# A change to a kernel

A Trainium2 kernel in raw Bass for eight cores. Each change is traced through the code before it is run; then its result is given, and at the end why.

## The inputs

From the reference program:

~~~python
kernel_name = 'mk_adaln_d1_jaxref_1024_5a232f'
~~~

The reference program's inputs, by name, type and shape, before any split over the cores:

~~~text
L0_attn_x: float32 [8, 4096, 1024]
L0_attn_norm1_w: float32 [1024]
L0_attn_norm1_b: float32 [1024]
L0_attn_wq: float32 [1024, 1024]
L0_attn_bq: float32 [1024]
L0_attn_wk: float32 [1024, 1024]
L0_attn_bk: float32 [1024]
L0_attn_wv: float32 [1024, 1024]
L0_attn_bv: float32 [1024]
L0_attn_wg: float32 [1024, 1024]
L0_attn_bg: float32 [1024]
L0_attn_wo: float32 [1024, 1024]
L0_attn_bo: float32 [1024]
L0_attn_gn_w: float32 [1024]
L0_attn_gn_b: float32 [1024]
L0_attn_norm2_w: float32 [1024]
L0_attn_norm2_b: float32 [1024]
L0_attn_w_in: float32 [1024, 5460]
L0_attn_b_in: float32 [5460]
L0_attn_w_out: float32 [2730, 1024]
L0_attn_b_out: float32 [1024]
L0_ffn_gamma1: float32 [1024]
L0_ffn_Wq: float32 [1024, 1024]
L0_ffn_bq: float32 [1024]
L0_ffn_Wdown: float32 [1024, 64]
L0_ffn_bdown: float32 [64]
L0_ffn_Wup: float32 [64, 2048]
L0_ffn_bup: float32 [2048]
L0_ffn_Wo: float32 [1024, 1024]
L0_ffn_bo: float32 [1024]
L0_ffn_gamma2: float32 [1024]
L0_ffn_Wg: float32 [1024, 8]
L0_ffn_bg: float32 [8]
L0_ffn_We: float32 [8, 1024, 1024]
L0_c: float32 [8, 1024]
L0_wmod: float32 [1024, 6144]
~~~

## The kernel

This version passes the check below. Parts that the changes do not touch are left out, as marked.

~~~python
import contextlib
import numpy as np
import concourse.bass as bass
import concourse.mybir as mybir
from concourse.bass_utils import run_bass_kernel_spmd
F32 = mybir.dt.float32
BF16 = mybir.dt.bfloat16
AF = mybir.ActivationFunctionType
ALU = mybir.AluOpType
AXL = mybir.AxisListType
D = 1024
NCH = 8
H = 16
HD = 64
T = 4096
TT = 256
NT = T // TT
CB = 128
NHID = 2730
NPD = 2816
NPC = 22
EPS1 = 1e-5
EPSR = 1e-6
# ... lines 24 to 52 left out
    wu, wg = w_in[:, :NHID], w_in[:, NHID:]
# ... lines 54 to 69 left out
        self.engine = engine
        return self
    def go(self, ins, name):
        ins.then_inc(self.sems[name], 1)
        self.count[name] = self.count.get(name, 0) + 1
        self.name = name
# ... lines 76 to 80 left out
def build(nc):
# ... lines 82 to 86 left out
    W_h = {k: din(k, [D, D]) for k in ("wq", "wk", "wv", "wg", "wo")}
    winp_h = din("winp", [D, 2 * NPD])
    woutp_h = din("woutp", [NPD, D])
    fWq_h = din("fWq", [D, D])
    fWdown_h = din("fWdown", [D, HD])
    fWup_h = din("fWup", [HD, 3 * D])
    fWo_h = din("fWo", [D, D])
    fWg_h = din("fWg", [D, 8])
    fWe_h = din("fWe", [8, D, D])
# ... lines 96 to 110 left out
    xf_s = dsc("xf_s", [T, D])
    MODS = ("sa", "A", "ga", "sb", "B", "gb")
    mod_s = dsc("mod_s", [6, 128, D])
    class Semaphores(dict):
        part = "s"
        def __missing__(self, name):
            self[name] = nc.alloc_semaphore(name=self.part + "_" + name)
            return self[name]
    S = Semaphores()
    dve_turn, act_turn, pool_turn = InTurn(S), InTurn(S), InTurn(S)
    def next_part(name):
        nc.clear_and_free_semaphores(list(S.values()))
        nc.all_engine_barrier()
        S.clear()
        S.part = name
        for turn in (dve_turn, act_turn, pool_turn):
            turn.count.clear()
    big = contextlib.ExitStack()
    def sb(name, shape, dt, stack):
        return stack.enter_context(nc.sbuf_tensor(name, list(shape), dt))
    NSUB = T // 128
    identb = sb("identb", [128, 128], BF16, big)
# ... lines 133 to 135 left out
    browA = sb("browA", [128, D], BF16, big)
    browB = sb("browB", [64, D], BF16, big)
# ... lines 138 to 147 stand in the diff
    GBLK = sb("GBLK", [128, 8], F32, wst)
    mods = {k: sb("mod_" + k, [128, D], F32, wst) for k in ("sa", "A")}
# ... lines 150 to 167 left out
    def s_sync(e):
# ... lines 169 to 175 left out
        for k in FMV:
            e.dma_start(out=fm(k)[:], in_=fmv_h[k]).then_inc(S["small"], 16)
# ... lines 178 to 185 left out
        e.wait_ge(S["modst"], 16 * 4)
# ... lines 187 to 193 stand in the diff
            e.dma_start(out=dst[:], in_=src).then_inc(S["w_ld"], 16)
        e.wait_ge(S["w_ld"], 16 * 9)
    def s_act(e):
        do = act_turn.on(e)
        e.wait_ge(S["cvec"], 16)
        do(e.activation(out=siluc[:], in_=c_sb[:], func=AF.Silu), "siluc")
        for s in range(3):
            strip_load(e, s, 4, 8, "stripA")
        for s in range(12):
            e.wait_ge(S["mod_mm"], s + 1)
            k = MODS[s // 2]
            do.go(e.activation(out=mods[k][:, 512 * (s % 2):512 * (s % 2 + 1)], in_=pb[s % 4][:],
                               func=AF.Identity,
                               bias=np.float32(1.0 if k in ("A", "B") else 0.0)), "modE")
# ... lines 208 to 210 left out
        do = dve_turn.on(e)
        e.wait_ge(S["siluc"], 1)
        do(e.tensor_copy(out=crep[:].rearrange("p (k m) -> p k m", m=128),
                         in_=siluc[:].unsqueeze(2).broadcast_to([128, 8, 128])), "crep")
# ... lines 215 to 227 left out
        do(e.tensor_scalar_mul(out=fm("bq")[:], in0=fm("bq")[:], scalar1=0.125), "va")
        do(e.tensor_scalar_mul(out=fm("f_bq")[:], in0=fm("f_bq")[:], scalar1=0.125), "va")
# ... lines 230 to 262 left out
    hrs = [sb("r_hrs%d" % i, [128, D], BF16, p1s) for i in range(2)]
    xnT = [sb("r_xnT%d" % i, [128, NCH * TT], BF16, p1s) for i in range(2)]
    qf, kf, gf = ([sb("r_%s%d" % (k, i), [128, NCH * TT], BF16, p1s) for i in range(2)]
                  for k in ("qf", "kf", "gf"))
    vt = [sb("r_vt%d" % i, [128, D], BF16, p1s) for i in range(3)]
# ... lines 268 to 272 left out
    sqb = sb("r_sqb", [128, D], F32, p1s)
    gnb = sb("r_gnb", [128, D], BF16, p1s)
    wf = sb("r_wf", [128, D], BF16, p1s)
    bst = sb("r_bst", [128, 12], F32, p1s)
# ... lines 277 to 283 stand in the diff
    sub_ok = lambda n: 0 <= n < NSUB
    tile_ok = lambda tau: 0 <= tau < NT
    ring_of, ring_wo, places = [], [], 0
    for s in SLOTS:
        tau, k = tiled(s)
        if tile_ok(tau):
# ... lines 290 to 302 stand in the diff
            if sub_ok(n):
# ... lines 304 to 312 left out
        for i in range(NH):
            e.wait_ge(S["xbst%d" % i], 16 * (NSUB // NH))
    def p1_pe(e):
# ... lines 316 to 337 left out
        def norm_transposes(tau):
            s = 2 * tau - 3
            for b in range(2):
                if b == 0 and sub_ok(s - 2):
                    e.wait_ge(S["gTE"], 8 * (s - 1))
# ... lines 343 to 352 left out
                tr.then_inc(S["xT"], 1)
        def project_fm(tau, key, base, groups):
            xv = tv(xnT[tau % 2])
            e.wait_ge(S["xTE"], 8 * (tau + 1))
            for j in groups:
                bank = ring_bank(("pE", 28 * tau + base + j + 1))
                for kc in range(NCH):
                    mm = e.matmul(bank[:, 0:TT], wv_[key][:, kc, 128 * j:128 * (j + 1)], xv[:, kc, :],
                                  start=(kc == 0), stop=(kc == NCH - 1))
                mm.then_inc(S["pj"], 1)
        def project_v(tau):
            xv = tv(xnT[tau % 2])
            for i in range(4):
                b, hf = i // 2, i % 2
                bank = ring_bank(("pE", 28 * tau + 16 + i + 1))
                for kc in range(NCH):
                    e.matmul(bank[:, 0:512], xv[:, kc, 128 * b:128 * (b + 1)],
                             wv_["wv"][:, kc, 512 * hf:512 * (hf + 1)], start=(kc == 0), stop=False)
                e.matmul(bank[:, 0:512], sel_rows("bv"), bias_rows("bv", hf),
                         start=False, stop=True).then_inc(S["pj"], 1)
        def key_transposes(s):
            e.wait_ge(S["xTE"], 8 * min((s + 1) // 2 + 1, NT))
            if s:
                e.wait_ge(S["G"], s)
            for j in range(NCH):
                tr = e.transpose(pb[4][:].bitcast(BF16)[:, 128 * j:128 * (j + 1)],
                                 tv(kf[s // 2 % 2])[:, j, 128 * (s % 2):128 * (s % 2 + 1)], identb[:])
            tr.then_inc(S["kT"], 1)
        def output(n):
            w = wf[:].rearrange("p (c t) -> p c t", t=128)
            e.wait_ge(S["gt"], n + 1)
            for hf in range(2):
# ... lines 385 to 388 left out
                e.matmul(bank[:, 0:512], sel_rows("bo"), bias_rows("bo", hf),
                         start=False, stop=True).then_inc(S["wo"], 1)
        def gate_transposes(n):
            e.wait_ge(S["gn"], n + 1)
            if n:
                e.wait_ge(S["gTE"], 8 * n)
            e.wait_ge(S["xTE"], 8 * min(n // 2 + 2, NT))
            for c in range(NCH):
                tr = e.transpose(pb[5][:].bitcast(BF16)[:, 128 * c:128 * (c + 1)],
                                 gnb[:, 128 * c:128 * (c + 1)], identb[:])
            tr.then_inc(S["gT"], 1)
        def retention(s):
            v = vt[s % 3][:]
            e.wait_ge(S["sp"], 4 * s + 4)
            e.wait_ge(S["qt"], s + 1)
# ... lines 404 to 407 left out
            for j in range(NCH):
# ... lines 409 to 415 left out
                                  start=False, stop=(hh == 1))
                if j % 4 == 3:
                    mm.then_inc(S["I"], 1)
            e.wait_ge(S["kd"], s + 1)
            e.wait_ge(S["xTE"], 8 * min((s + 1) // 2 + 1, NT))
            for j in range(NCH):
                for hh in range(2):
                    o = 128 * j + 64 * hh
                    mm = e.matmul(pb[4][64 * hh:64 * (hh + 1), 64 * j:64 * (j + 1)], Kd[:, o:o + 64],
                                  v[:, o:o + 64], start=True, stop=True, tile_position=(0, 64 * hh))
            mm.then_inc(S["GU"], 1)
        e.wait_ge(S["zero"], 1)
        for s in SLOTS:
# ... lines 429 to 436 left out
            if sub_ok(s):
# ... lines 438 to 450 stand in the diff
                retention(s)
    def p1_act(e):
        do = act_turn.on(e)
        pe_group = {}
        def evict(out, n, func, **kw):
            g = pe_group["n"] = pe_group.get("n", 0) + 1
            e.wait_ge(S["pj"], g)
            bank = pb[2 + ring_of[g - 1] % 2]
            do.go(e.activation(out=out, in_=bank[:, 0:n], func=func, **kw), "pE")
# ... lines 460 to 465 stand in the diff
                var = m.rearrange("p (a b) -> p a b", b=2)[:, :, 1]
                if sub_ok(n + 1):
# ... lines 468 to 472 left out
            if sub_ok(n):
                do(e.activation(out=sm1[:], in_=m[:, 0:1], func=AF.Copy, scale=m[:, 1:2]), "aa")
                do(e.activation(out=sm1[:], in_=sm1[:], func=AF.Copy, scale=np.float32(-1.0)), "aa")
                if n >= 2:
# ... lines 477 to 520 stand in the diff
                for hh in range(2):
# ... lines 522 to 525 left out
            for j in range(NCH):
                if tile_ok(tau):
                    if k == 0:
                        evict(tv(kf[p])[:, j, :], TT, AF.Identity, bias=fm("bk")[:, j:j + 1])
                    else:
# ... lines 531 to 547 stand in the diff
        do(e.memset(mv[:], 1.0), "va")
        do(e.memset(Gbd[:], 0.0), "zero")
        def masked(s, half):
            for hh in range(2):
                o = 128 * (8 * hh + 4 * half)
                e.wait_ge(S["St"], 4 * s + 2 * half + 2)
                do.go(e.tensor_tensor(out=spt[:, o:o + 512], in0=pb[hh][:], in1=DTc[:, o:o + 512],
                                      op=ALU.mult), "sp")
        for s in SLOTS:
            n = s - 1
            if sub_ok(n):
# ... lines 559 to 563 left out
                e.wait_ge(S["GU"], n + 1)
# ... lines 565 to 570 left out
            if sub_ok(n):
# ... lines 572 to 576 left out
                e.wait_ge(S["gq"], 2 * n + 2)
# ... lines 578 to 639 left out
            if sub_ok(n):
                for hf in range(2):
                    e.wait_ge(S["wo"], 2 * n + hf + 1)
# ... lines 643 to 646 left out
            if sub_ok(n):
# ... lines 648 to 650 left out
                                  in_=xs[n % 2][:, 512 * hf:512 * (hf + 1)]), "va")
# ... lines 652 to 659 stand in the diff
    p1s.close()
# ... lines 661 to 669 stand in the diff
    nr2 = [sb("nr2_%d" % i, [128, D], BF16, p2s) for i in range(4)]
# ... lines 671 to 675 left out
    bst2 = sb("bst2", [128, 12], F32, p2s)
# ... lines 677 to 683 stand in the diff
    def p2_sync(e):
# ... lines 685 to 712 left out
# ... lines 713 to 724 stand in the diff
                if f == 0:
                    e.wait_ge(S["nrm"], 4 * (t + 1))
                if 4 * t + f >= 2:
                    e.wait_ge(S["xTE"], 2 * (4 * t + f - 1))
# ... lines 729 to 733 left out
                tr.then_inc(S["xT"], 1)
        def output(t, i):
            n = 4 * t + i
            if i == 0:
                e.wait_ge(S["sv"], NPC * (t + 1))
            if n == 0:
                e.wait_ge(S["wout"], 16)
            for hf in range(2):
# ... lines 742 to 747 left out
                e.matmul(bank[:, 0:512], sel_rows("b_out"), bias_rows("b_out", hf),
                         start=False, stop=True).then_inc(S["wo"], 1)
        norm_transposes(0, range(4))
        for t in range(NT2):
            e.wait_ge(S["xTE"], 8 * (t + 1))
# ... lines 753 to 765 stand in the diff
# ... lines 766 to 771 left out
    def p2_act(e):
        do = act_turn.on(e)
# ... lines 774 to 780 left out
        def norm_out(t):
            if t:
                e.wait_ge(S["uv"], 2 * NPC * t)
            for f in range(4):
                e.wait_ge(S["xT"], 4 * t + f + 1)
                for c in range(2):
                    ch = 2 * f + c
                    do.go(e.activation(out=xt2v[:, ch, :],
                                       in_=pb[4 + f % 2][:].bitcast(BF16)[:, 512 * c:512 * (c + 1)],
                                       func=AF.Identity, scale=fm("w2")[:, ch:ch + 1],
                                       bias=fm("b2")[:, ch:ch + 1]), "xTE")
        rstd(0)
        norm_out(0)
        for t in range(NT2):
            for j in range(NPC):
                m = NPC * t + j
                e.wait_ge(S["uv"], 2 * m + 1)
                if m >= 2:
                    e.wait_ge(S["sv"], m - 1)
                do.go(e.activation(out=su2[m % 2][:], in_=pb[2 * (j % 2)][:, 0:TT2], func=AF.Silu,
                                   bias=fm("cuv")[:, 2 * j:2 * j + 1]), "su")
# ... lines 802 to 805 left out
    def p2_dve(e):
        do = dve_turn.on(e)
# ... lines 808 to 827 left out
        for t in range(NT2):
            if t:
                e.wait_ge(S["wo"], 8 * t)
            for j in range(NPC):
                m = NPC * t + j
                e.wait_ge(S["uv"], 2 * m + 2)
# ... lines 834 to 841 left out
            for h in range(8 * t, 8 * t + 8):
# ... lines 843 to 846 left out
                e.wait_ge(S["wo"], h + 1)
# ... lines 848 to 851 left out
    with nc.Block() as blk:
# ... lines 853 to 856 left out
        blk.tensor(p2_pe)
# ... lines 858 to 886 stand in the diff
    ln3 = sb("ln3", [128, 8], F32, p3s)
    rstd3 = sb("rstd3", [128, 4], F32, p3s)
# ... lines 889 to 938 stand in the diff
                for kc in range(NCH):
# ... lines 940 to 947 stand in the diff
                    mm = e.matmul(pb[2 + n % 2][:, 0:TT], wqv[:, kc, 128 * j:128 * (j + 1)],
                                  hv[:, kc, :], start=(kc == 0), stop=(kc == NCH - 1))
                mm.then_inc(S["pj3"], 1)
                n += 1
                for kind in range(3):
                    e.wait_ge(S["pE3"], max(n - 1, 33 * tau + 1))
                    e.matmul(pb[2 + n % 2][:, 0:TT],
                             fWu_sb[:, D * kind + 128 * j:D * kind + 128 * (j + 1)], z_bf[:],
                             start=True, stop=True).then_inc(S["pj3"], 1)
                    n += 1
        def value_transposes(tau):
# ... lines 959 to 969 stand in the diff
# ... lines 970 to 983 left out
        def values(s):
# ... lines 985 to 991 stand in the diff
                vo = 128 * (8 * (s % 2) + g)
                for par in range(2):
                    for sw in range(2):
                        vc, pc = vo + 64 * (par ^ sw), 64 * (8 * par + g) + 32 * sw
                        for q4 in range(4):
                            rows = slice(32 * q4, 32 * (q4 + 1))
                            mm = e.matmul(pb[4 + q4][64 * par:64 * (par + 1), 32 * g:32 * (g + 1)],
                                          v[rows, vc:vc + 64], p[rows, pc:pc + 32],
                                          start=(sw == 0), stop=(sw == 1),
                                          tile_position=(32 * q4, 64 * par))
# ... lines 1002 to 1055 stand in the diff
                                   scale=np.float32(0.125), bias=fm("f_bq")[:, j:j + 1]), "pE3")
                n += 1
                for kind in range(3):
                    e.wait_ge(S["pj3"], n + 1)
                    dst = vv3[:, :, j] if kind == 2 else kv3[:, :, kind, j]
                    do.go(e.activation(out=dst, in_=quads(pb[2 + n % 2]), func=AF.Identity,
                                       bias=fm("f_bup")[:, 8 * kind + j:8 * kind + j + 1]), "pE3")
                    n += 1
        def values_out(tau):
            if tau >= 2:
                e.wait_ge(S["O3"], 8 * (tau - 1))
            for b in range(2):
                e.wait_ge(S["vT3"], 2 * tau + b + 1)
                do.go(e.activation(out=VT[tau % 2][:, D * b:D * (b + 1)],
                                   in_=pb[4 + 3 * b][:].bitcast(BF16)[:, 0:D], func=AF.Copy), "vTE3")
# ... lines 1071 to 1092 stand in the diff
                do(e.activation(out=rho3[:, i:i + 1], in_=ln3[:, i:i + 1], func=AF.Exp,
# ... lines 1094 to 1103 stand in the diff
                                bias=np.float32(EPS1)), "aa")
                do.go(e.activation(out=rstd3[:, i:i + 1], in_=ln3[:, 4 + i:5 + i], func=AF.Exp,
                                   scale=np.float32(-0.5)), "rs3")
    def p3_dve(e):
        do = dve_turn.on(e)
        e.wait_ge(S["k3"], 16 * 4)
# ... lines 1110 to 1116 stand in the diff
                    e.wait_ge(S["O3"], 4 * n + 4)
# ... lines 1118 to 1120 left out
            if 0 <= s < NSUB:
# ... lines 1122 to 1127 left out
                do(e.reduce_max(out=smx[:, 0:16], in_=Smv, axis=AXL.X), "va")
# ... lines 1129 to 1152 stand in the diff
                e.wait_ge(S["exp3"], s + 1)
                do(e.reduce_sum(out=smx[:, 16:32], in_=Smv, axis=AXL.X), "va")
                do(e.reciprocal(out=smx[:, 32:48], in_=smx[:, 16:32]), "va")
                do(e.tensor_tensor(out=Pmv, in0=Smv,
                                   in1=smx[:, 32:48].unsqueeze(2).broadcast_to([128, 16, 64]),
# ... lines 1158 to 1166 stand in the diff
                    do(e.bn_stats(out=bst[:, 6 * hf:6 * (hf + 1)],
# ... lines 1168 to 1186 stand in the diff
        blk.vector(p3_dve)
        blk.scalar(p3_act)
        blk.tensor(p3_pe)
# ... lines 1190 to 1197 stand in the diff
    x14 = [sb("x14_%d" % i, [128, D], F32, p4s) for i in range(2)]
# ... lines 1199 to 1205 left out
    g4 = sb("g4", [128, 16], F32, p4s)
# ... lines 1207 to 1213 stand in the diff
        e.dma_start(out=bgrep[:], in_=fbgrep_h).then_inc(S["k4"], 16)
# ... lines 1215 to 1288 left out
        do = act_turn.on(e)
# ... lines 1290 to 1316 left out
        do = dve_turn.on(e)
# ... lines 1318 to 1349 left out
        do = pool_turn.on(e)
# ... lines 1351 to 1387 left out
        wq=g("L0_attn_wq"), wk=g("L0_attn_wk"), wv=g("L0_attn_wv"),
        wg=g("L0_attn_wg"), wo=g("L0_attn_wo"),
        winp=wp, woutp=woutp,
# ... lines 1391 to 1418 left out
~~~

## The check

Each version is built for the chip and then run in the instruction-level simulator with its race detector on. The run must end, and the outputs must be finite and agree with the reference within bounds. A version can fail by a data race, a semaphore race, a deadlock, NaN or inf, wrong values, a read of memory that it has not written, or a refusal by the build. The simulator fills memory that was never written with NaN and refuses most reads of bytes that still belong to an earlier tile.

## Change 1, to the kernel above

~~~diff
--- before.py
+++ after.py
@@ -138,10 +138,15 @@
     brows = {"bv": (browA, 0), "bo": (browA, 64), "b_out": (browB, 0)}
     sel_rows = lambda k: onesel[brows[k][1]:brows[k][1] + 64, :]
     bias_rows = lambda k, hf: brows[k][0][brows[k][1]:brows[k][1] + 64, 512 * hf:512 * (hf + 1)]
+    wbig = sb("wbig", [128, 4 * NCH * D], BF16, big)
+    region = [wbig[:, NCH * D * i:NCH * D * (i + 1)] for i in range(4)]
+    ahead = {k: nc.alloc_semaphore(name="ahead_" + k) for k in
+             ["w3"] + ["winp%d" % i for i in range(11)]}
     pb = [big.enter_context(nc.psum_tensor(f"pb{i}", [128, 512], F32)) for i in range(8)]
     fm = lambda k: fmt[k]
     wst = contextlib.ExitStack()
-    wsb = {k: sb("w_" + k, [128, NCH * D], BF16, wst) for k in W_h}
+    wsb = {k: region[i] for i, k in enumerate(("wq", "wk", "wv", "wg"))}
+    wsb["wo"] = sb("w_wo", [128, NCH * D], BF16, wst)[:]
     DTc = sb("sb_DTc", [128, H * 128], BF16, wst)
     GROWc = sb("sb_GROWc", [128, 8 * 128], BF16, wst)
     GCOLW = sb("sb_GCOLW", [128, D], BF16, wst)
@@ -187,7 +192,7 @@
         e.wait_ge(S["small"], 16 * (2 + len(FMV)))
     def s_pool(e):
         for k in ("wq", "wk", "wv", "wg", "wo"):
-            e.dma_start(out=wsb[k][:].rearrange("p (c n) -> p c n", n=D),
+            e.dma_start(out=wsb[k].rearrange("p (c n) -> p c n", n=D),
                         in_=W_h[k].rearrange("(c p) n -> p c n", p=128)).then_inc(S["w_ld"], 16)
         for dst, src in ((DTc, cons_h["DTc"]), (GROWc, cons_h["GROWc"]), (GCOLW, cons_h["GCOLWc"]),
                          (identb, cons_h["identc"])):
@@ -277,7 +282,7 @@
     mv = sb("r_mv", [128, 2 * 4], F32, p1s)
     sm1 = sb("r_sm1", [128, 1], F32, p1s)
     gst = sb("r_gst", [128, 6 * 16], F32, p1s)
-    wv_ = {k: wsb[k][:].rearrange("p (c n) -> p c n", n=D) for k in wsb}
+    wv_ = {k: wsb[k].rearrange("p (c n) -> p c n", n=D) for k in wsb}
     tv = lambda t: t[:].rearrange("p (c t) -> p c t", t=TT)
     SLOTS = range(-7, NSUB + 3)
     tiled = lambda s: (s // 2 + 1, s % 2)
@@ -290,13 +295,12 @@
             n = 8 if k == 0 else 4
             ring_of += range(places, places + n)
             places += n
-        for hf in range(2):
-            if tile_ok(tau):
-                ring_of += range(places, places + 4)
-                places += 4
-            if hf == 0 and sub_ok(s - 2):
-                ring_wo += range(places, places + 2)
-                places += 2
+        if tile_ok(tau):
+            ring_of += range(places, places + 8)
+            places += 8
+        if sub_ok(s - 2):
+            ring_wo += range(places, places + 2)
+            places += 2
     def p1_sync(e):
         for s in SLOTS:
             n = s + 7
@@ -438,13 +442,11 @@
                 key_transposes(s)
                 scores(s, 1)
             if tile_ok(tau):
-                project_fm(tau, *(("wk", 8) if k == 0 else ("wg", 20)), range(4))
+                project_fm(tau, *(("wk", 8) if k == 0 else ("wg", 20)), range(NCH))
             if k == 1 and tile_ok(tau + 1):
                 norm_transposes(tau + 1)
             if sub_ok(s - 2):
                 output(s - 2)
-            if tile_ok(tau):
-                project_fm(tau, *(("wk", 8) if k == 0 else ("wg", 20)), range(4, NCH))
             if sub_ok(s - 1):
                 gate_transposes(s - 1)
             if sub_ok(s):
@@ -460,6 +462,34 @@
         for s in SLOTS:
             tau, k = tiled(s)
             p = tau % 2
+            if tile_ok(tau) and tau >= 2:
+                if k == 0:
+                    e.wait_ge(S["St"], 8 * (tau - 1))
+                    e.wait_ge(S["qt"], 2 * (tau - 1))
+                    e.wait_ge(S["kT"], 2 * (tau - 1))
+                else:
+                    e.wait_ge(S["GU"], 2 * tau - 1)
+            for j in range(NCH):
+                if tile_ok(tau) and k == 0:
+                    evict(tv(qf[p])[:, j, :], TT, AF.Identity, scale=np.float32(0.125),
+                          bias=fm("bq")[:, j:j + 1])
+                if tile_ok(tau) and k == 1 and j % 2 == 1:
+                    i = j // 2
+                    evict(vt[(2 * tau + i // 2) % 3][:, 512 * (i % 2):512 * (i % 2 + 1)], 512, AF.Copy)
+                n = s - 1
+                if sub_ok(n) and j == 3:
+                    if n:
+                        e.wait_ge(S["gn"], n)
+                    for hf in range(2):
+                        e.wait_ge(S["gs"], 2 * n + hf + 1)
+                        do.go(e.activation(out=sqb[:, 512 * hf:512 * (hf + 1)], in_=pb[6 + hf][:],
+                                           func=AF.Square), "gq")
+                if sub_ok(n) and j == 6:
+                    e.wait_ge(S["gv"], n + 1)
+                    do(e.activation(out=gst[:, 48:64], in_=gst[:, 48:64], func=AF.Ln,
+                                    bias=np.float32(EPS1)), "aa")
+                    do.go(e.activation(out=gst[:, 64:80], in_=gst[:, 48:64], func=AF.Exp,
+                                       scale=np.float32(-0.5)), "gr")
             n = s + 4
             m = mv[:, 4 * ((s - 1) % 2):4 * ((s - 1) % 2 + 1)]
             if sub_ok(n) or sub_ok(n + 1):
@@ -477,44 +507,6 @@
                     e.wait_ge(S["xT"], 2 * (n // 2))
                 do(e.activation(out=hrs[n % 2][:], in_=hs[n % NH][:], func=AF.Identity,
                                 scale=m[:, 1:2], bias=sm1[:]), "n2")
-            if tile_ok(tau) and tau >= 2:
-                if k == 0:
-                    e.wait_ge(S["St"], 8 * (tau - 1))
-                    e.wait_ge(S["qt"], 2 * (tau - 1))
-                    e.wait_ge(S["kT"], 2 * (tau - 1))
-                else:
-                    e.wait_ge(S["GU"], 2 * tau - 1)
-            for j in range(NCH):
-                if tile_ok(tau) and k == 0:
-                    evict(tv(qf[p])[:, j, :], TT, AF.Identity, scale=np.float32(0.125),
-                          bias=fm("bq")[:, j:j + 1])
-                if tile_ok(tau) and k == 1 and j % 2 == 1:
-                    i = j // 2
-                    evict(vt[(2 * tau + i // 2) % 3][:, 512 * (i % 2):512 * (i % 2 + 1)], 512, AF.Copy)
-                n = s - 2
-                if sub_ok(n):
-                    if j == 0:
-                        e.wait_ge(S["gT"], n + 1)
-                        if n:
-                            e.wait_ge(S["wo"], 2 * n)
-                    do.go(e.activation(out=wf[:, 128 * j:128 * (j + 1)],
-                                       in_=pb[5][:].bitcast(BF16)[:, 128 * j:128 * (j + 1)],
-                                       func=AF.Identity, scale=fm("gnw")[:, j:j + 1],
-                                       bias=fm("gnb")[:, j:j + 1]), "gTE")
-                n = s - 1
-                if sub_ok(n) and j == 3:
-                    if n:
-                        e.wait_ge(S["gn"], n)
-                    for hf in range(2):
-                        e.wait_ge(S["gs"], 2 * n + hf + 1)
-                        do.go(e.activation(out=sqb[:, 512 * hf:512 * (hf + 1)], in_=pb[6 + hf][:],
-                                           func=AF.Square), "gq")
-                if sub_ok(n) and j == 6:
-                    e.wait_ge(S["gv"], n + 1)
-                    do(e.activation(out=gst[:, 48:64], in_=gst[:, 48:64], func=AF.Ln,
-                                    bias=np.float32(EPS1)), "aa")
-                    do.go(e.activation(out=gst[:, 64:80], in_=gst[:, 48:64], func=AF.Exp,
-                                       scale=np.float32(-0.5)), "gr")
             n = s - 1
             if sub_ok(n) and n + 1 < NSUB:
                 e.wait_ge(S["G"], n + 1)
@@ -531,17 +523,27 @@
                         if j == 0 and tau >= 2:
                             e.wait_ge(S["gt"], 2 * (tau - 1))
                         evict(tv(gf[p])[:, j, :], TT, AF.Silu, bias=fm("bg")[:, j:j + 1])
-                if j == 3 and k == 1 and tile_ok(tau + 1):
-                    xv = tv(xnT[(tau + 1) % 2])
-                    if tau >= 1:
-                        e.wait_ge(S["pj"], 28 * tau)
-                    for b in range(2):
-                        e.wait_ge(S["xT"], 2 * (tau + 1) + b + 1)
-                        for c in range(4):
-                            do.go(e.activation(out=xv[:, 4 * b + c, :],
-                                               in_=pb[5 - b][:].bitcast(BF16)[:, 256 * c:256 * (c + 1)],
-                                               func=AF.Identity, scale=fm("w1")[:, 4 * b + c:4 * b + c + 1],
-                                               bias=fm("b1")[:, 4 * b + c:4 * b + c + 1]), "xTE")
+            if k == 1 and tile_ok(tau + 1):
+                xv = tv(xnT[(tau + 1) % 2])
+                if tau >= 1:
+                    e.wait_ge(S["pj"], 28 * tau)
+                for b in range(2):
+                    e.wait_ge(S["xT"], 2 * (tau + 1) + b + 1)
+                    for c in range(4):
+                        do.go(e.activation(out=xv[:, 4 * b + c, :],
+                                           in_=pb[5 - b][:].bitcast(BF16)[:, 256 * c:256 * (c + 1)],
+                                           func=AF.Identity, scale=fm("w1")[:, 4 * b + c:4 * b + c + 1],
+                                           bias=fm("b1")[:, 4 * b + c:4 * b + c + 1]), "xTE")
+            n = s - 1
+            if sub_ok(n):
+                e.wait_ge(S["gT"], n + 1)
+                if n:
+                    e.wait_ge(S["wo"], 2 * n)
+                for c in range(NCH):
+                    do.go(e.activation(out=wf[:, 128 * c:128 * (c + 1)],
+                                       in_=pb[5][:].bitcast(BF16)[:, 128 * c:128 * (c + 1)],
+                                       func=AF.Identity, scale=fm("gnw")[:, c:c + 1],
+                                       bias=fm("gnb")[:, c:c + 1]), "gTE")
     def p1_dve(e):
         do = dve_turn.on(e)
         do(e.memset(G[:], 0.0), "va")
@@ -652,8 +654,15 @@
                 if n >= 2:
                     e.wait_ge(S["rs"], n - 1)
                 do(e.bn_aggr(out=m[:, 2:4], in_=bst[:]), "vx")
+    def p1_pool(e):
+        for i in range(8):
+            e.wait_ge(S["pj"], 28 * (NT - 1) + (8, 16, 20, 28)[i // 2])
+            e.dma_start(out=wbig[:, 4096 * i:4096 * (i + 1)].rearrange("p (c n) -> p c n", n=512),
+                        in_=winp_h[:, 512 * i:512 * (i + 1)].rearrange("(c p) n -> p c n", p=128),
+                        ).then_inc(ahead["winp%d" % i], 16)
     with nc.Block() as blk:
         blk.sync(p1_sync)
+        blk.gpsimd(p1_pool)
         blk.vector(p1_dve)
         blk.scalar(p1_act)
         blk.tensor(p1_pe)
@@ -661,9 +670,12 @@
     wst.close()
     next_part("f")
     p2s = contextlib.ExitStack()
+    fWq_sb, fWo_sb = region[0], region[1]
+    fWu_sb = wbig[0:HD, 2 * NCH * D:2 * NCH * D + 3 * D]
+    fWd_sb = wbig[:, 2 * NCH * D + 3 * D:2 * NCH * D + 3 * D + NCH * HD]
     TT2 = 512
     NT2 = T // TT2
-    winp_sb = sb("winp_sb", [128, NCH * 2 * NPD], BF16, p2s)
+    wtail = sb("wtail", [128, 3 * 4096], BF16, p2s)
     wout_sb = sb("wout_sb", [128, NPC * D], BF16, p2s)
     garep = sb("garep", [128, D], F32, p2s)
     xb2 = [sb("xb2_%d" % i, [128, D], F32, p2s) for i in range(4)]
@@ -677,7 +689,9 @@
     mv2 = sb("mv2", [128, 8], F32, p2s)
     ln2 = sb("ln2", [128, 4], F32, p2s)
     rs2 = sb("rs2", [128, 4], F32, p2s)
-    winv = winp_sb[:].rearrange("p (c n) -> p c n", n=2 * NPD)
+    strips = [wbig[:, 4096 * i:4096 * (i + 1)] for i in range(8)]
+    strips += [wtail[:, 4096 * i:4096 * (i + 1)] for i in range(3)]
+    strips = [w.rearrange("p (c n) -> p c n", n=512) for w in strips]
     woutv = wout_sb[:].rearrange("p (c n) -> p c n", n=D)
     xt2v = xt2[:].rearrange("p (c t) -> p c t", t=TT2)
     sv3 = s_bf[:].rearrange("p (c t) -> p c t", t=TT2)
@@ -713,12 +727,17 @@
         for i in range(3):
             e.wait_ge(S["x1st%d" % i], 16 * len(range(i, 2 * NSUB, 3)))
     def p2_pool(e):
-        for i in range(11):
-            e.dma_start(out=winv[:, :, 512 * i:512 * (i + 1)],
+        for i in range(8, 11):
+            e.dma_start(out=strips[i],
                         in_=winp_h[:, 512 * i:512 * (i + 1)].rearrange("(c p) n -> p c n", p=128),
-                        ).then_inc(S["winp%d" % i], 16)
+                        ).then_inc(ahead["winp%d" % i], 16)
         e.dma_start(out=woutv, in_=woutp_h.rearrange("(c p) n -> p c n", p=128)).then_inc(S["wout"], 16)
         e.wait_ge(S["wout"], 16)
+        e.wait_ge(S["uv"], 2 * NPC * NT2)
+        for dst, src, n in ((fWq_sb, fWq_h, D), (fWd_sb, fWdown_h, HD), (fWo_sb, fWo_h, D)):
+            e.dma_start(out=dst.rearrange("p (c n) -> p c n", n=n),
+                        in_=src.rearrange("(c p) n -> p c n", p=128)).then_inc(ahead["w3"], 16)
+        e.dma_start(out=fWu_sb, in_=fWup_h).then_inc(ahead["w3"], 16)
     def p2_pe(e):
         def norm_transposes(t, fills):
             for f in fills:
@@ -753,13 +772,13 @@
             for j in range(NPC):
                 m = NPC * t + j
                 if t == 0:
-                    e.wait_ge(S["winp%d" % (j // 2)], 16)
+                    e.wait_ge(ahead["winp%d" % (j // 2)], 16)
                 for ug in range(2):
                     if m >= 2:
                         e.wait_ge(S["su" if ug == 0 else "sv"], m - 1)
                     for kc in range(NCH):
                         mm = e.matmul(pb[2 * (j % 2) + ug][:, 0:TT2],
-                                      winv[:, kc, 256 * j + 128 * ug:256 * j + 128 * (ug + 1)],
+                                      strips[j // 2][:, kc, 256 * (j % 2) + 128 * ug:256 * (j % 2) + 128 * (ug + 1)],
                                       xt2v[:, kc, :], start=(kc == 0), stop=(kc == NCH - 1))
                     mm.then_inc(S["uv"], 1)
             if t + 1 < NT2:
@@ -858,29 +877,25 @@
     p2s.close()
     next_part("h")
     wes = contextlib.ExitStack()
-    we_sb = [sb("we_sb%d" % x, [128, NCH * D], BF16, wes) for x in range(2)]
+    we_sb = [region[3], sb("we_sb1", [128, NCH * D], BF16, wes)[:]]
     p3s = contextlib.ExitStack()
-    fWq_sb = sb("fWq_sb", [128, NCH * D], BF16, p3s)
-    fWd_sb = sb("fWd_sb", [128, NCH * HD], BF16, p3s)
-    fWu_sb = sb("fWu_sb", [HD, 3 * D], BF16, p3s)
-    fWo_sb = sb("fWo_sb", [128, NCH * D], BF16, p3s)
     Brep = sb("Brep", [128, D], F32, p3s)
     sbrep = sb("sbrep", [128, D], F32, p3s)
     borep = sb("borep", [128, D], F32, p3s)
     qmask = sb("qmask", [128, 64], F32, p3s)
     x1b = [sb("x1b%d" % i, [128, D], F32, p3s) for i in range(3)]
-    hbs = [sb("hb%d" % i, [128, D], F32, p3s) for i in range(7)]
+    hbs = [sb("hb%d" % i, [128, D], F32, p3s) for i in range(8)]
     hrs = [sb("hr%d" % i, [128, D], BF16, p3s) for i in range(4)]
     hnT = [sb("hnT%d" % i, [128, NCH * TT], BF16, p3s) for i in range(2)]
     Qs = [sb("Qs%d" % i, [128, NCH * TT], BF16, p3s) for i in range(2)]
     Kc = [sb("Kc%d" % i, [128, 2 * NCH * TT], BF16, p3s) for i in range(2)]
-    Vf = sb("Vf", [128, NCH * TT], BF16, p3s)
+    Vf = [sb("Vf%d" % i, [128, NCH * TT], BF16, p3s) for i in range(2)]
     VT = [sb("VT%d" % i, [128, NCH * TT], BF16, p3s) for i in range(2)]
     z_bf = sb("z_bf", [HD, TT], BF16, p3s)
     Sm = sb("Sm", [128, D], F32, p3s)
     Pm = sb("Pm", [128, D], BF16, p3s)
-    PT = [sb("PT%d" % i, [128, D], BF16, p3s) for i in range(2)]
-    Of = [sb("Of%d" % i, [128, D], BF16, p3s) for i in range(2)]
+    spare = [wbig[:, 19968 + D * i:19968 + D * (i + 1)] for i in range(4)]
+    PT, Of = spare[0:2], spare[2:4]
     sq_junk = sb("sq_junk", [128, D], BF16, p3s)
     bst = sb("bst", [128, 12], F32, p3s)
     mv = sb("mv", [128, 4 * 2], F32, p3s)
@@ -889,50 +904,55 @@
     ssq3 = sb("ssq3", [128, 4], F32, p3s)
     rho3 = sb("rho3", [128, 4], F32, p3s)
     smx = sb("smx", [128, 48], F32, p3s)
-    wqv = fWq_sb[:].rearrange("p (c n) -> p c n", n=D)
-    wdv = fWd_sb[:].rearrange("p (c n) -> p c n", n=HD)
-    wov = fWo_sb[:].rearrange("p (c n) -> p c n", n=D)
+    wqv = fWq_sb.rearrange("p (c n) -> p c n", n=D)
+    wdv = fWd_sb.rearrange("p (c n) -> p c n", n=HD)
+    wov = fWo_sb.rearrange("p (c n) -> p c n", n=D)
     Smv = Sm[:].rearrange("p (g c) -> p g c", c=64)
     Pmv = Pm[:].rearrange("p (g c) -> p g c", c=64)
-    SLOTS = range(-6, NSUB + 1)
+    SLOTS = range(-7, NSUB + 1)
     tiled = lambda s: (s // 2 + 1, s % 2)
     def p3_sync(e):
         e.dma_start(out=borep[:], in_=fborep_h).then_inc(S["k3"], 16)
         e.dma_start(out=qmask[:], in_=cons_h["qmaskc"]).then_inc(S["k3"], 16)
         e.dma_start(out=Brep[:], in_=mod_s[4]).then_inc(S["k3"], 16)
         e.dma_start(out=sbrep[:], in_=mod_s[3]).then_inc(S["k3"], 16)
-        for s in SLOTS:
-            n = s + 6
+        for s in range(-7, NSUB + 2):
+            tau, k = tiled(s)
+            if 0 <= tau < NT:
+                e.wait_ge(S["pj3"], 33 * tau + 17 * k + 3)
+            n = s + 7
             if n < NSUB:
                 if n >= 3:
                     e.wait_ge(S["h3"], n - 2)
                 e.dma_start(out=x1b[n % 3][:], in_=x1_s[128 * n:128 * (n + 1), :],
                             ).then_inc(S["x13_%d" % (n % 3)], 16)
-            if s >= 1:
-                n = s - 1
+            if s >= 2:
+                n = s - 2
                 e.wait_ge(S["xf3"], 2 * n + 2)
-                e.dma_start(out=xf_s[128 * n:128 * (n + 1), :], in_=hbs[n % 7][:],
-                            ).then_inc(S["xf3st%d" % (n % 7)], 16)
-        for i in range(7):
-            e.wait_ge(S["xf3st%d" % i], 16 * len(range(i, NSUB, 7)))
+                e.dma_start(out=xf_s[128 * n:128 * (n + 1), :], in_=hbs[n % 8][:],
+                            ).then_inc(S["xf3st%d" % (n % 8)], 16)
+        for i in range(8):
+            e.wait_ge(S["xf3st%d" % i], 16 * (NSUB // 8))
     def p3_pe(e):
         def head_transposes(tau):
+            s = 2 * tau - 3
             for b in range(2):
-                if tau:
-                    e.wait_ge(S["vTE3"], 2 * tau)
+                if s >= 1:
+                    e.wait_ge(S["OE3"], 4 * s)
+                    e.wait_ge(S["vTE3"], 2 * (s // 2 + 1))
                 for c in range(4):
                     for k in range(2):
-                        s = 2 * tau + k
+                        n = 2 * tau + k
                         if b + c == 0:
-                            e.wait_ge(S["hr3"], s + 1)
+                            e.wait_ge(S["hr3"], n + 1)
                         tr = e.transpose(
                             pb[4 + 3 * b][:].bitcast(BF16)[:, 256 * c + 128 * k:256 * c + 128 * (k + 1)],
-                            hrs[s % 4][:, 128 * (4 * b + c):128 * (4 * b + c + 1)], identb[:])
+                            hrs[n % 4][:, 128 * (4 * b + c):128 * (4 * b + c + 1)], identb[:])
                 tr.then_inc(S["hT3"], 1)
-        def project(tau, k):
+        def project(tau, k, part):
             hv = hnT[tau % 2][:].rearrange("p (c t) -> p c t", t=TT)
             n = 33 * tau + 17 * k
-            if k == 0:
+            if part == 0 and k == 0:
                 e.wait_ge(S["hTE3"], 8 * (tau + 1))
                 if n:
                     e.wait_ge(S["pE3"], n - 1)
@@ -940,8 +960,8 @@
                     mm = e.matmul(pb[2 + n % 2][0:HD, 0:TT], wdv[:, kc, :], hv[:, kc, :],
                                   start=(kc == 0), stop=(kc == NCH - 1))
                 mm.then_inc(S["pj3"], 1)
-                n += 1
-            for j in range(4 * k, 4 * k + 4):
+            n += 1 - k + 8 * part
+            for j in range(4 * k + 2 * part, 4 * k + 2 * part + 2):
                 if n >= 2:
                     e.wait_ge(S["pE3"], n - 1)
                 for kc in range(NCH):
@@ -959,11 +979,11 @@
             e.wait_ge(S["pE3"], 33 * (tau + 1))
             e.wait_ge(S["hTE3"], 8 * (tau + 1))
             if tau:
-                e.wait_ge(S["OE3"], 8 * tau)
+                e.wait_ge(S["OE3"], 4 * 2 * tau)
             for b in range(2):
                 for g in range(8):
                     tr = e.transpose(pb[4 + 3 * b][:].bitcast(BF16)[:, 128 * g:128 * (g + 1)],
-                                     Vf[:, 128 * (8 * b + g):128 * (8 * b + g + 1)], identb[:])
+                                     Vf[tau % 2][:, 128 * (8 * b + g):128 * (8 * b + g + 1)], identb[:])
                 tr.then_inc(S["vT3"], 1)
         def scores(s):
             q, kk = Qs[s // 2 % 2], Kc[s // 2 % 2]
@@ -985,7 +1005,7 @@
             v, p = VT[s // 2 % 2], PT[s % 2]
             e.wait_ge(S["vTE3"], 2 * (s // 2 + 1))
             e.wait_ge(S["PT3"], s + 1)
-            e.wait_ge(S["hTE3"], 8 * min(s // 2 + 2, NT))
+            e.wait_ge(S["hTE3"], 8 * min((s + 3) // 2 + 1, NT))
             if s:
                 e.wait_ge(S["xf3"], 2 * s)
             for g in range(8):
@@ -1002,54 +1022,57 @@
                             if g == 7 and par + sw == 2:
                                 mm.then_inc(S["O3"], 1)
         def output(s):
-            o = Of[s % 2][:].rearrange("p (j t) -> p j t", t=128)
+            o = Of[s % 2].rearrange("p (j t) -> p j t", t=128)
             e.wait_ge(S["OE3"], 4 * s + 4)
             for hf in range(2):
                 for j in range(NCH):
                     mm = e.matmul(pb[5 + hf][:, 0:512], o[:, j, :], wov[:, j, 512 * hf:512 * (hf + 1)],
                                   start=(j == 0), stop=(j == NCH - 1))
                 mm.then_inc(S["wo3"], 1)
-        e.wait_ge(S["w3"], 16 * 4)
+        e.wait_ge(ahead["w3"], 16 * 4)
         for s in SLOTS:
             tau, k = tiled(s)
+            if s >= 1:
+                values(s - 1)
             if 0 <= s < NSUB:
                 scores(s)
+            if 0 <= tau < NT:
+                project(tau, k, 0)
             if 0 <= s < NSUB and k == 0:
                 value_transposes(s // 2)
+            if k == 1 and 0 <= tau + 1 < NT:
+                head_transposes(tau + 1)
             if s >= 1:
                 output(s - 1)
             if 0 <= tau < NT:
-                if k == 0:
-                    head_transposes(tau)
-                project(tau, k)
-            if 0 <= s < NSUB:
-                values(s)
+                project(tau, k, 1)
     def p3_act(e):
         do = act_turn.on(e)
-        def head_out(tau, b):
+        def head_out(tau):
             hv = hnT[tau % 2][:].rearrange("p (c t) -> p c t", t=TT)
-            e.wait_ge(S["hT3"], 2 * tau + b + 1)
-            if tau >= 2 and b == 0:
+            if tau >= 2:
                 e.wait_ge(S["pj3"], 33 * (tau - 1))
-            for c in range(4):
-                do.go(e.activation(out=hv[:, 4 * b + c, :],
-                                   in_=pb[4 + 3 * b][:].bitcast(BF16)[:, 256 * c:256 * (c + 1)],
-                                   func=AF.Copy, scale=fm("gamma1")[:, 4 * b + c:4 * b + c + 1]), "hTE3")
-        def project_out(tau, k):
+            for b in range(2):
+                e.wait_ge(S["hT3"], 2 * tau + b + 1)
+                for c in range(4):
+                    do.go(e.activation(out=hv[:, 4 * b + c, :],
+                                       in_=pb[4 + 3 * b][:].bitcast(BF16)[:, 256 * c:256 * (c + 1)],
+                                       func=AF.Copy, scale=fm("gamma1")[:, 4 * b + c:4 * b + c + 1]),
+                          "hTE3")
+        def project_out(tau, k, part):
             qv3 = Qs[tau % 2][:].rearrange("p (q j t) -> p q j t", t=4, j=NCH)
             kv3 = Kc[tau % 2][:].rearrange("p (q s j t) -> p q s j t", s=2, t=4, j=NCH)
-            vv3 = Vf[:].rearrange("p (q j t) -> p q j t", t=4, j=NCH)
+            vv3 = Vf[tau % 2][:].rearrange("p (q j t) -> p q j t", t=4, j=NCH)
             n = 33 * tau + 17 * k
-            if k == 0:
+            if k == 0 and part == 0:
                 e.wait_ge(S["pj3"], n + 1)
                 do.go(e.activation(out=z_bf[:], in_=pb[2 + n % 2][0:HD, 0:TT], func=AF.Identity,
                                    bias=fbdown[:]), "pE3")
-                n += 1
                 if tau >= 2:
                     e.wait_ge(S["S3"], 4 * (tau - 1))
-            if tau and k == 0:
-                e.wait_ge(S["vT3"], 2 * tau)
-            for j in range(4 * k, 4 * k + 4):
+                    e.wait_ge(S["vT3"], 2 * (tau - 1))
+            n += 1 - k + 8 * part
+            for j in range(4 * k + 2 * part, 4 * k + 2 * part + 2):
                 e.wait_ge(S["pj3"], n + 1)
                 quads = lambda bank: bank[:, 0:TT].rearrange("p (q t) -> p q t", t=4)
                 do.go(e.activation(out=qv3[:, :, j], in_=quads(pb[2 + n % 2]), func=AF.Identity,
@@ -1071,22 +1094,22 @@
         for s in SLOTS:
             tau, k = tiled(s)
             proj = 0 <= tau < NT
+            if proj:
+                project_out(tau, k, 0)
             if 0 <= s < NSUB and k == 0:
                 values_out(s // 2)
-            if proj and k == 0:
-                head_out(tau, 0)
+            if k == 1 and 0 <= tau + 1 < NT:
+                head_out(tau + 1)
             if 0 <= s < NSUB:
                 e.wait_ge(S["sub3"], s + 1)
                 do.go(e.activation(out=Sm[:], in_=Sm[:], func=AF.Exp), "exp3")
             if proj:
-                if k == 0:
-                    head_out(tau, 1)
-                project_out(tau, k)
-            if 0 <= s + 4 < NSUB:
-                n = s + 4
+                project_out(tau, k, 1)
+            if 0 <= s + 5 < NSUB:
+                n = s + 5
                 i = n % 4
                 e.wait_ge(S["h3"], n + 1)
-                do(e.activation(out=sq_junk[:], in_=hbs[n % 7][:], func=AF.Square,
+                do(e.activation(out=sq_junk[:], in_=hbs[n % 8][:], func=AF.Square,
                                 accum_out=ssq3[:, i:i + 1]), "aa")
                 do(e.activation(out=ln3[:, i:i + 1], in_=ssq3[:, i:i + 1], func=AF.Ln,
                                 scale=np.float32(INVD), bias=np.float32(EPSR)), "aa")
@@ -1094,10 +1117,10 @@
                                 scale=np.float32(-0.5)), "aa")
                 if n >= 4:
                     e.wait_ge(S["hT3"], 2 * ((n - 4) // 2 + 1))
-                do.go(e.activation(out=hrs[i][:], in_=hbs[n % 7][:], func=AF.Copy,
+                do.go(e.activation(out=hrs[i][:], in_=hbs[n % 8][:], func=AF.Copy,
                                    scale=rho3[:, i:i + 1]), "hr3")
-            if 0 <= s + 5 < NSUB:
-                n = s + 5
+            if 0 <= s + 6 < NSUB:
+                n = s + 6
                 i = n % 4
                 e.wait_ge(S["bn3"], n + 1)
                 do(e.activation(out=ln3[:, 4 + i:5 + i], in_=mv[:, 2 * i + 1:2 * i + 2], func=AF.Ln,
@@ -1110,7 +1133,7 @@
         for s in SLOTS:
             if s >= 1:
                 n = s - 1
-                ov = Of[n % 2][:].rearrange("p (j g q t) -> p g q j t", g=8, q=4, t=4)
+                ov = Of[n % 2].rearrange("p (j g q t) -> p g q j t", g=8, q=4, t=4)
                 if n >= 2:
                     e.wait_ge(S["wo3"], 2 * (n - 1))
                 for q4 in range(4):
@@ -1129,24 +1152,16 @@
                 do(e.tensor_tensor(out=Smv, in0=Smv,
                                    in1=smx[:, 0:16].unsqueeze(2).broadcast_to([128, 16, 64]),
                                    op=ALU.subtract), "sub3")
-            if s >= 1:
-                n = s - 1
-                e.wait_ge(S["hb3"], n + 1)
-                for hf in range(2):
-                    e.wait_ge(S["wo3"], 2 * n + hf + 1)
-                    do.go(e.tensor_tensor(out=hbs[n % 7][:, 512 * hf:512 * (hf + 1)],
-                                          in0=pb[5 + hf][:, 0:512],
-                                          in1=hbs[n % 7][:, 512 * hf:512 * (hf + 1)], op=ALU.add), "xf3")
-            if 0 <= s + 4 < NSUB:
-                n = s + 4
+            if 0 <= s + 5 < NSUB:
+                n = s + 5
                 i = n % 4
                 e.wait_ge(S["rs3"], n + 1)
-                if n >= 7:
-                    e.wait_ge(S["xf3st%d" % (n % 7)], 16 * (n // 7))
-                do(e.scalar_tensor_tensor(out=hbs[n % 7][:], in0=x1b[n % 3][:],
+                if n >= 8:
+                    e.wait_ge(S["xf3st%d" % (n % 8)], 16 * (n // 8))
+                do(e.scalar_tensor_tensor(out=hbs[n % 8][:], in0=x1b[n % 3][:],
                                           scalar=mv[:, 2 * i:2 * i + 1], in1=Brep[:],
                                           op0=ALU.subtract, op1=ALU.mult), "va")
-                do(e.scalar_tensor_tensor(out=hbs[n % 7][:], in0=hbs[n % 7][:],
+                do(e.scalar_tensor_tensor(out=hbs[n % 8][:], in0=hbs[n % 8][:],
                                           scalar=rstd3[:, i:i + 1], in1=sbrep[:],
                                           op0=ALU.mult, op1=ALU.add), "h3")
             if 0 <= s < NSUB:
@@ -1158,9 +1173,17 @@
                                    op=ALU.mult), "va")
                 if s >= 2:
                     e.wait_ge(S["O3"], 4 * (s - 1))
-                do(e.transpose(out=PT[s % 2][:], in_=Pm[:]), "PT3")
-            if 0 <= s + 5 < NSUB:
-                n = s + 5
+                do(e.transpose(out=PT[s % 2], in_=Pm[:]), "PT3")
+            if s >= 1:
+                n = s - 1
+                e.wait_ge(S["hb3"], n + 1)
+                for hf in range(2):
+                    e.wait_ge(S["wo3"], 2 * n + hf + 1)
+                    do.go(e.tensor_tensor(out=hbs[n % 8][:, 512 * hf:512 * (hf + 1)],
+                                          in0=pb[5 + hf][:, 0:512],
+                                          in1=hbs[n % 8][:, 512 * hf:512 * (hf + 1)], op=ALU.add), "xf3")
+            if 0 <= s + 6 < NSUB:
+                n = s + 6
                 i = n % 4
                 e.wait_ge(S["x13_%d" % (n % 3)], 16 * (n // 3 + 1))
                 for hf in range(2):
@@ -1168,19 +1191,15 @@
                                   in_=x1b[n % 3][:, 512 * hf:512 * (hf + 1)]), "va")
                 do(e.bn_aggr(out=mv[:, 2 * i:2 * i + 2], in_=bst[:]), "bn3")
     def p3_pool(e):
-        for dst, src, n in ((fWq_sb, fWq_h, D), (fWd_sb, fWdown_h, HD), (fWo_sb, fWo_h, D)):
-            e.dma_start(out=dst[:].rearrange("p (c n) -> p c n", n=n),
-                        in_=src.rearrange("(c p) n -> p c n", p=128)).then_inc(S["w3"], 16)
-        e.dma_start(out=fWu_sb[:], in_=fWup_h).then_inc(S["w3"], 16)
-        for x in range(2):
-            e.dma_start(out=we_sb[x][:].rearrange("p (c n) -> p c n", n=D),
-                        in_=fWe_h[x].rearrange("(c p) n -> p c n", p=128)).then_inc(S["we%d" % x], 16)
         do = pool_turn.on(e)
         e.wait_ge(S["k3"], 16 * 4)
         for n in range(NSUB):
             e.wait_ge(S["hr3"], n + 1)
-            do.go(e.tensor_tensor(out=hbs[n % 7][:], in0=hbs[n % 7][:], in1=borep[:], op=ALU.add), "hb3")
-        e.wait_ge(S["w3"], 16 * 4)
+            do.go(e.tensor_tensor(out=hbs[n % 8][:], in0=hbs[n % 8][:], in1=borep[:], op=ALU.add), "hb3")
+            if n in (16, 20):
+                x = (n - 16) // 4
+                e.dma_start(out=we_sb[x].rearrange("p (c n) -> p c n", n=D),
+                            in_=fWe_h[x].rearrange("(c p) n -> p c n", p=128)).then_inc(S["we%d" % x], 16)
     with nc.Block() as blk:
         blk.sync(p3_sync)
         blk.gpsimd(p3_pool)
@@ -1190,8 +1209,9 @@
     p3s.close()
     p4s = contextlib.ExitStack()
     NM = T // 512
-    for x in range(2, 8):
-        we_sb.append(sb("we_sb%d" % x, [128, NCH * D], BF16, p4s))
+    we_sb += region[0:3]
+    for x in range(5, 8):
+        we_sb.append(sb("we_sb%d" % x, [128, NCH * D], BF16, p4s)[:])
     gbrep = sb("gbrep", [128, D], F32, p4s)
     bgrep = sb("bgrep", [128, 8], F32, p4s)
     accs = [sb("acc%d" % i, [128, 4 * D], F32, p4s) for i in range(2)]
@@ -1207,7 +1227,7 @@
     gates = [sb("gate%d" % i, [128, 32], F32, p4s) for i in range(2)]
     wgv = fWg_sb[:].rearrange("p (c n) -> p c n", n=8)
     lgv = lg[:].rearrange("p (i e) -> p i e", e=8)
-    wev = [w[:].rearrange("p (c n) -> p c n", n=D) for w in we_sb]
+    wev = [w.rearrange("p (c n) -> p c n", n=D) for w in we_sb]
     NG = 64
     PREP = 5
     def p4_sync(e):
~~~

### Trace

**1. Hunks in order.**
- `wbig` (64 KiB per partition) joins `big`. `region[0..3]` hold wq, wk, wv, wg, and `ahead` semaphores are allocated outside `S`.
- `[:]` changes on `wsb` handles.
- Part 1 ring: 8 fm places, then 2 `wo` places.
- `p1_pe`: wk/wg is projected in one go, then `norm_transposes(tau + 1)`, `output(s - 2)`, `gate_transposes(s - 1)`.
- `p1_act`: the q/v evictions move up. The `xTE` block leaves `j == 3` and follows the whole j loop. `gTE` moves to the slot's end with `n = s - 1`.
- `p1_pool` (new) loads winp strips 0..7 over dying weights.
- Part 2: `strips`, `wtail`, and late loads of fWq, fWd, fWo, fWu.
- Part 3: eight `hbs`, two `Vf`, `spare` for PT/Of, a split `project`, values one slot later, `head_transposes(tau + 1)` in odd slots.
- Part 4: `we_sb` partly in regions.

**2. Prefetch in part 1.** Strips 0,1 are elements 0..8191, which is region 0 (wq). The wait is `28 * 15 + 8`. The `pj` order within a tile is q 8, k 8, v 4, g 8, so the thresholds 8, 16, 20, 28 fall exactly where each weight is dead. `pj` sits on the last matmul of a group, and the Trainium skill states that matmuls complete in program order. PE waits on `ahead["winp%d"]` before reading. `ahead` is not in `S`, so `next_part` does not clear it. Strip 10 ends at 3*4096 in `wtail`. These close.

**3. Region map in part 3.** fWu occupies 16384..19455, fWd 19456..19967, spare 19968..24063. `region[3]` starts at 24576 and receives we0. There is no overlap. The loads wait for `uv` = 2*22*8, the last reader of the strips, and PE waits `ahead["w3"]` at 64. Part 4's list is region3, we1, regions 0..2, then three new tiles: eight in all. The loads of regions 0..2 and of the three new tiles are left out.

**4. Space in part 3.** The listed p3 tiles come to about 124,100 bytes, `wbig` 65,536 and `we_sb1` 16,384, making about 206,000. identb, browA and browB add 4,352, giving about 210,400. The rest of `big` is left out, so the total cannot be formed against about 212,800. This stays an open risk only.

**5. Part 1 ring.** PE issues 8 q (or 4 v), 8 fm, then 2 wo. The ring list says `n`, then 8, then 2. ACT evicts in `pj` order. These agree.

**6. PSUM banks 4 and 5 in part 1: are tile tau+1's transposes evicted before those banks are rewritten?** The evictor reads `pb[5 - b]`: bank 5 for b = 0, bank 4 for b = 1. Slot 1: `tiled(1)` = (1, 1), so PE calls `norm_transposes(2)`. Its eviction raises `xTE` from 16 to 24. Later in the same slot PE calls:
- `gate_transposes(0)`: writes `pb[5]`; waits `gn >= 1` and `xTE >= 8 * min(0 // 2 + 2, NT)` = 16.
- `retention(1)`: writes `pb[4]` with the GU matmuls; waits `sp`, `qt`, `kd` and `xTE >= 8 * min((1 + 1) // 2 + 1, NT)` = 16.

Sixteen covers tiles 0 and 1 only. Tile 2 needs 20 for bank 5 and 24 for bank 4.

**7. Did another edge cover this in the old code?** There, PE issued `project_fm(..., range(4, NCH))` between the norm transposes and the gate transposes. ACT did the `xTE` block at `j == 3`, before evicting groups 4..7. With two ring banks, group 6 could not start until group 4's eviction, which ACT issues after the `xTE` block. ScalarE is strict FIFO by the Trainium skill, so the ring wait on `pE` stood in for the short count. The old constant was adequate only through that edge.

**8. Does the new code keep any such edge?** All eight wg groups are now issued before `norm_transposes(tau + 1)`, and ACT evicts all eight before the `xTE` block. The last `pE` of the slot therefore precedes `xTE`. At slot 1 `output(-1)` is skipped, so PE goes straight from the norm transposes to `gate_transposes(0)`.

Could `gn` carry it? `gn` for n = 0 follows ACT's `gr`, issued at `j == 6` of the first loop, before the wg evictions and before `xTE`. Its `gTE` wait is skipped for n = 0; for larger n it asks 8*n, the gates evicted at the end of the previous ACT slot. Neither orders tile 2.

Could `retention` be covered? `gate_transposes` does not wait for its own eviction. `sp` comes from DVE masking of scores issued earlier, and `kd` from key transposes issued earlier in the slot. Lines 404 to 407 are left out; the explicit `xTE` wait after them asks only 16.

**9. Middle and last trips.** Slot 11: tau = 6, so tile 7 is transposed and 8*8 = 64 is required. `gate_transposes(10)` waits 8*7 = 56 and `retention(11)` waits 8*7 = 56. `output(9)` sits between, but its ring banks wait at most for the wg evictions, which still precede `xTE`; its `gt` wait concerns gate 9, already evicted in slot 10. Slot 27: tau = 14, tile 15, 128 required; gate 26 waits 8*15 = 120. So every odd slot from 1 to 27 has the gap. Even slots are covered by the q projection's wait `xTE >= 8 * (tau + 1)`, if it precedes the gate transposes there, as its ring order suggests.

**10. Kind of failure.** PE writes bank 5 (and 4) while ACT's reads of the same bytes are unordered with it. The skill says a TensorE write and a ScalarE read in one bank and quadrant collide. If the write landed first, xnT would also be wrong, but a race detector need not see that timing.

**11. Part 3 waits.** Slot 0: `value_transposes(0)` waits `hTE3 >= 8`, while tile 1's heads, issued in slot -1, need 16; `project(1, 0, 0)`, issued just before, waits 16, so it closes. `values(1)` in slot 2 waits 8*((1+3)//2+1) = 24, exactly tile 2. `head_transposes(2)` in slot 1 waits `OE3 >= 4` and `vTE3 >= 2`, after `values(0)` was issued; closed. `hbs`: n = s+5 reuses the slot of s-3, which sync stores in iteration s-1; no cycle. Group numbers: k = 0 gives 33tau+1, k = 1 gives 33tau+17, each part adds 8; consistent on both engines.

**12. Deadlock in part 1.** ACT's `gTE` for n = s-1 waits `gT >= s`, which PE issues in slot s after `gn`, made before it. There is no cycle.

**13. Weighing.** The gap of steps 6 to 9 rests on printed waits and occurs in part 1, ahead of anything in part 3. Space is a lesser, unclosed risk that the build would meet first. The forecast is a data race on PSUM banks 5 and 4 between PE's gate transposes or GU matmuls and ACT's eviction of the next tile's transposes.

Verdict before the run: it fails with a data race (chance of passing: 17 in 100).

### Result

The version failed with a data race.

~~~text
PsumBankConflict: PSUM bank conflict (core 0): Activation READ(pb5) and the earlier PE WRITE(pb5) both use PSUM bank 5, partitions 0-31, and nothing orders them: the earlier instruction is PE instruction #696 and engine Activation is only synchronized with PE instructions through #680.
Prior Instruction I-5589 :  PE Matmult out=[dt.bfloat16@pb5_set+896:[[1024, 128], [1, 128]]] in=[dt.bfloat16@identb_set:[[128, 128], [1, 128]], dt.bfloat16@r_gnb_set+896:[[1024, 128], [1, 128]]] start_tensor_calc=True stop_tensor_calc=True is_transpose=True tile_size=(128, 128) tile_position=(0, 0)  update:S[r_gT]++1
Current Instruction I-2872 : ACT Activation out=[dt.bfloat16@r_xnT0_set:[[2048, 128], [1, 256]]] in=[dt.bfloat16@pb5_set:[[1024, 128], [1, 256]], dt.float32@v_b1_set:[[8, 128], [1, 1]], dt.float32@v_w1_set:[[8, 128], [1, 1]], 0] func=ActivationFunctionType.Identity  update:S[r_xTE]++1
~~~

## Trying a fix

Steps 6 to 9 found it: `pb5_set+896` is chunk 7 of `gate_transposes` (PE #696), the ACT read into `r_xnT0` is tile `tau + 1` in the `xTE` block, and ACT knows PE only through #680. The same short count stands in `retention` for bank 4; both need the newest tile.

~~~diff
--- before.py
+++ after.py
@@ -397,5 +397,5 @@
             if n:
                 e.wait_ge(S["gTE"], 8 * n)
-            e.wait_ge(S["xTE"], 8 * min(n // 2 + 2, NT))
+            e.wait_ge(S["xTE"], 8 * min(n // 2 + 3, NT))
             for c in range(NCH):
                 tr = e.transpose(pb[5][:].bitcast(BF16)[:, 128 * c:128 * (c + 1)],
@@ -422,5 +422,5 @@
                     mm.then_inc(S["I"], 1)
             e.wait_ge(S["kd"], s + 1)
-            e.wait_ge(S["xTE"], 8 * min((s + 1) // 2 + 1, NT))
+            e.wait_ge(S["xTE"], 8 * min((s + 3) // 2 + 1, NT))
             for j in range(NCH):
                 for hh in range(2):
~~~

At slot 1 both waits become 24, at slot 11 they are 64, and in even slots they name the newest tile already transposed. ACT raises those counts before it needs `gT` of the same slot, so no cycle appears on printed lines. `key_transposes` runs before the norm transposes and keeps its count; its even slots likely lean on the q projection's wait. A later fault in part 3 or 4 remains the main risk. Chance of passing: 77 in 100.

The patched version passed the check.

The run confirms that the two raised waits remove the reported race and bring no deadlock; the patched version was not run on a chip. The patch cures the fault. The gate transposes now also wait for the bank 4 copies, which they do not need: bank 5 alone would need 20 at slot 1, not 24. In every odd slot from 1 on, `gate_transposes` stands before `retention` on PE and asks for the same count, so with the first hunk in place the `retention` hunk holds nothing further; neither hunk was tested alone. `key_transposes` still counts one tile short in even slots; the try's cover for it is a guess at left-out lines.

## Why change 1 failed

The next writer of a PSUM bank must wait for the copies of the tile that now stands in it, because engines are ordered only by semaphores. Before the change the ring did this for the short count: wg groups 4 to 7 followed `norm_transposes`, and the ring's wait on group 4's `pE`, which ACT issues after the `j == 3` copies, held PE back.

A chip could be harmed: gate transposes may overwrite unread tile data, and an overlap in time within one bank and quadrant is the collision of step 10.

The trace in hindsight. The forecast was right. Step 8 decided it: every edge left to the gate transposes precedes the tile's copies. In step 10 the byte overlap holds for the gate set as a whole; the printed pair shares only the bank, elements 896 on against 0 to 255. The even-slot remark in step 9 leans on the left-out place of the q projection, but the printed wk projection makes the same `xTE` wait ahead of the gate transposes. The `output(9)` ring claim leans on left-out lines. The bank 4 gap of step 6 was not reported by the run; the patched version closes it. The space doubt of steps 4 and 13 is settled: this version was built and reached the simulator.

To carry over. When work between a PSUM write and the next writer of that bank is moved, recount the next writer's explicit wait for the tile now in the bank; an ordering through another ring's semaphore may have covered a count that was one tile short.
